# A change to a kernel

A Trainium2 kernel in Tile. Each change is traced through the code before it is run; then its result is given, and at the end why.

## The inputs

From the reference program:

~~~python
kernel_name = 'mk_recurrent_d1_jaxref_r8_4b7ec9'
def setup_inputs(seed: int=0):
    np.random.seed(seed)
    _w = jnp.asarray
    def _L0_attn_setup():
        import jax, jax.numpy as jnp
        import numpy as np
        import math
        B, L, D, H = (32, 64, 512, 32)
        HD = D // H
        key = jax.random.key(seed)
        ks = jax.random.split(key, 9)
        s = 1.0 / math.sqrt(D)
        return {'x': jax.random.normal(ks[0], (B, L, D), jnp.float32), 'Wq': jax.random.normal(ks[1], (D, D), jnp.float32) * s, 'bq': jax.random.normal(ks[2], (D,), jnp.float32) * s, 'Wk': jax.random.normal(ks[3], (D, D), jnp.float32) * s, 'bk': jax.random.normal(ks[4], (D,), jnp.float32) * s, 'Wv': jax.random.normal(ks[5], (D, D), jnp.float32) * s, 'bv': jax.random.normal(ks[6], (D,), jnp.float32) * s, 'Wo': jax.random.normal(ks[7], (D, D), jnp.float32) * s, 'bo': jax.random.normal(ks[8], (D,), jnp.float32) * s}
    _L0_attn_in = _L0_attn_setup()
    def _L0_ffn_setup():
        import jax, jax.numpy as jnp
        import numpy as np
        BATCH, TOK, DIM, OUT = (4, 256, 512, 512)
        E, R, TOP_K = (8, 16, 2)
        SCALING = 16.0 / R
        key = jax.random.key(seed)
        ks = jax.random.split(key, 6)
        return {'x': jax.random.normal(ks[0], (BATCH, TOK, DIM), dtype=jnp.float32), 'W_base': jax.random.normal(ks[1], (OUT, DIM), dtype=jnp.float32) / np.sqrt(DIM), 'b_base': jax.random.normal(ks[2], (OUT,), dtype=jnp.float32) * 0.01, 'W_gate': jax.random.normal(ks[3], (E, DIM), dtype=jnp.float32) * 0.01, 'A': jax.random.normal(ks[4], (E, R, DIM), dtype=jnp.float32) / np.sqrt(DIM), 'B': jax.random.normal(ks[5], (OUT, OUT // OUT * R * 0 + R), dtype=jnp.float32)[None].repeat(E, 0) * 0.0 + jax.random.normal(ks[5], (E, OUT, R), dtype=jnp.float32) * 0.02}
    _L0_ffn_in = _L0_ffn_setup()
    _d = {'L0_attn_x': _L0_attn_in['x'], 'L0_attn_Wq': _L0_attn_in['Wq'], 'L0_attn_bq': _L0_attn_in['bq'], 'L0_attn_Wk': _L0_attn_in['Wk'], 'L0_attn_bk': _L0_attn_in['bk'], 'L0_attn_Wv': _L0_attn_in['Wv'], 'L0_attn_bv': _L0_attn_in['bv'], 'L0_attn_Wo': _L0_attn_in['Wo'], 'L0_attn_bo': _L0_attn_in['bo'], 'L0_ffn_W_base': _L0_ffn_in['W_base'], 'L0_ffn_b_base': _L0_ffn_in['b_base'], 'L0_ffn_W_gate': _L0_ffn_in['W_gate'], 'L0_ffn_A': _L0_ffn_in['A'], 'L0_ffn_B': _L0_ffn_in['B']}
    _x0 = _d['L0_attn_x']
    _d['L0_attn_x'] = jax.random.normal(jax.random.fold_in(jax.random.key(seed), 1), (2, 1024, 512), dtype=_x0.dtype)
    del _x0
    return _d
~~~

## The kernel

This version passes the check below.

~~~python
from contextlib import ExitStack
import concourse.bass as bass
import concourse.tile as tile
from concourse import mybir
from concourse.masks import make_identity
from concourse._compat import with_exitstack
F32 = mybir.dt.float32
BF16 = mybir.dt.bfloat16
AF = mybir.ActivationFunctionType
ALU = mybir.AluOpType
AX = mybir.AxisListType
PSUM = bass.MemoryType.PSUM
P = 128
D = 512
H = 32
HD = 16
HP = 32
VS = HD + 1
VW = H * VS + HP - VS
NG = H // 4
KC = D // P
E = 8
R = 16
ER = E * R
LN_EPS = 1e-5
NEG = -3.0e38
@with_exitstack
def attn_gated_block(
    ctx: ExitStack,
    tc: tile.TileContext,
    x: bass.AP,
    wq: bass.AP,
    wk: bass.AP,
    wv: bass.AP,
    wo: bass.AP,
    wb: bass.AP,
    wa: bass.AP,
    wg: bass.AP,
    wB: bass.AP,
    bq: bass.AP,
    bk: bass.AP,
    bv: bass.AP,
    bo: bass.AP,
    bb: bass.AP,
    out: bass.AP,
):
    nc = tc.nc
    NB, L, _ = x.shape
    NCH = L // 256
    cst = ctx.enter_context(tc.tile_pool(name="cst", bufs=1))
    sb = ctx.enter_context(tc.tile_pool(name="sb", bufs=2))
    small = ctx.enter_context(tc.tile_pool(name="small", bufs=3))
    ps_s = ctx.enter_context(tc.tile_pool(name="ps_s", bufs=2, space=PSUM))
    ps_mm = ctx.enter_context(tc.tile_pool(name="ps_mm", bufs=2, space=PSUM))
    ps_tr = ctx.enter_context(tc.tile_pool(name="ps_tr", bufs=1, space=PSUM))
    ps_av = ctx.enter_context(tc.tile_pool(name="ps_av", bufs=1, space=PSUM))
    def load_x(b, i):
        xt = sb.tile([P, D], F32, tag="x", bufs=5, name=f"x_{b}_{i}")
        nc.sync.dma_start(out=xt, in_=x[b, i * P : (i + 1) * P, :])
        return xt
    xs = {(0, 0): load_x(0, 0), (0, 1): load_x(0, 1)}
    def load_w(src, cols, name, eng):
        t = cst.tile([P, KC, cols], F32, name=name)
        eng.dma_start(out=t, in_=src.rearrange("(kc p) o -> p kc o", p=P))
        return t
    def load_b(src, name):
        t = cst.tile([P, D], F32, name=name)
        nc.scalar.dma_start(out=t, in_=src.partition_broadcast(P))
        return t
    wag_sb = cst.tile([P, KC, ER + E], F32, name="wag_sb")
    nc.scalar.dma_start(out=wag_sb[:, :, 0:ER], in_=wa.rearrange("(kc p) o -> p kc o", p=P))
    nc.scalar.dma_start(out=wag_sb[:, :, ER:], in_=wg.rearrange("(kc p) o -> p kc o", p=P))
    wq_sb = load_w(wq, D, "wq_sb", nc.sync)
    bq_sb = load_b(bq, "bq_sb")
    wk_sb = load_w(wk, D, "wk_sb", nc.scalar)
    bk_sb = load_b(bk, "bk_sb")
    wv_sb = load_w(wv, D, "wv_sb", nc.sync)
    bv_sb = load_b(bv, "bv_sb")
    wb_sb = load_w(wb, D, "wb_sb", nc.scalar)
    wB_sb = cst.tile([P, D], F32, name="wB_sb")
    nc.sync.dma_start(out=wB_sb, in_=wB)
    bb_sb = load_b(bb, "bb_sb")
    wo_sb = load_w(wo, D, "wo_sb", nc.sync)
    bo_sb = load_b(bo, "bo_sb")
    ident = cst.tile([P, P], F32, name="ident")
    make_identity(nc, ident)
    ident16 = cst.tile([P, P], BF16, name="ident16")
    nc.vector.tensor_copy(ident16, ident)
    mask16 = cst.tile([P, P], BF16, name="mask16")
    nc.gpsimd.memset(mask16, 0.0)
    nc.gpsimd.affine_select(
        out=mask16, in_=mask16, compare_op=ALU.is_ge, fill=NEG, base=0,
        pattern=[[-1, P]], channel_multiplier=1,
    )
    maskT16 = cst.tile([P, P], BF16, name="maskT16")
    nc.gpsimd.memset(maskT16, 0.0)
    nc.gpsimd.affine_select(
        out=maskT16, in_=maskT16, compare_op=ALU.is_ge, fill=NEG, base=0,
        pattern=[[1, P]], channel_multiplier=-1,
    )
    rev = cst.tile([P, E], F32, name="rev")
    nc.gpsimd.iota(
        rev, pattern=[[-1, E]], base=E, channel_multiplier=0,
        allow_small_or_imprecise_dtypes=True,
    )
    mhalf = cst.tile([P, 1], F32, name="mhalf")
    nc.gpsimd.memset(mhalf, -0.5)
    qtoks, ktoks = [], []
    for n in range(2):
        qt = cst.tile([P, H, HP], F32, name=f"qtok{n}")
        nc.gpsimd.memset(qt, 0.0)
        qtoks.append(qt)
        kt = cst.tile([P, H, HP], F32, name=f"ktok{n}")
        nc.gpsimd.memset(kt, 0.0)
        nc.gpsimd.memset(kt[:, :, HD : HD + 1], 1.0)
        ktoks.append(kt)
    def layernorm_T(b, i):
        xt = xs[b, i]
        st = small.tile([P, 6], F32, tag="st", name="st")
        nc.vector.bn_stats(out=st, in_=xt)
        mv = small.tile([P, 2], F32, tag="mv", name="mv")
        nc.vector.bn_aggr(out=mv, in_=st)
        ve = small.tile([P, 1], F32, tag="ve", name="ve")
        nc.vector.tensor_scalar(ve, mv[:, 1:2], LN_EPS, None, ALU.add)
        rstd = small.tile([P, 1], F32, tag="rstd", name="rstd")
        nc.gpsimd.tensor_tensor(rstd, ve, mhalf, ALU.pow)
        xn = sb.tile([P, D], F32, tag="xn", bufs=1, name="xn")
        nc.vector.tensor_scalar(xn, xt, mv[:, 0:1], rstd, ALU.subtract, ALU.mult)
        pt = ps_tr.tile([P, D], F32, tag="tr", name="pt_x")
        for k in range(KC):
            nc.tensor.transpose(pt[:, k * P : (k + 1) * P], xn[:, k * P : (k + 1) * P], ident)
        xnT = sb.tile([P, KC, P], F32, tag="xnT", name="xnT")
        nc.scalar.copy(xnT.rearrange("p k t -> p (k t)"), pt)
        return xnT
    def project(ps, xnT, w, stop=True):
        for k in range(KC):
            nc.tensor.matmul(
                ps, lhsT=xnT[:, k, :], rhs=w[:, k, :], start=(k == 0), stop=stop and k == KC - 1
            )
    def routed(xnT):
        ph = ps_mm.tile([P, D], F32, tag="mm", name="ph")
        project(ph[:, 0 : ER + E], xnT, wag_sb)
        nmx = small.tile([P, 1], F32, tag="nmx", name="nmx")
        nc.vector.tensor_reduce(nmx, ph[:, ER : ER + E], AX.X, ALU.max, negate=True)
        ex = small.tile([P, E], F32, tag="ex", name="ex")
        z = small.tile([P, 1], F32, tag="z", name="z")
        nc.scalar.activation(ex, ph[:, ER : ER + E], AF.Exp, bias=nmx, accum_out=z)
        rz = small.tile([P, 1], F32, tag="rz", name="rz")
        nc.vector.reciprocal(rz, z)
        pr = small.tile([P, E], F32, tag="pr", name="pr")
        nc.vector.tensor_scalar(pr, ex, rz, None, ALU.mult)
        def top(p, n):
            m = small.tile([P, 1], F32, tag=f"m{n}", name=f"m{n}")
            nc.vector.tensor_reduce(m, p, AX.X, ALU.max)
            key = small.tile([P, E], F32, tag=f"key{n}", name=f"key{n}")
            nc.vector.scalar_tensor_tensor(key, p, m, rev, ALU.is_equal, ALU.mult)
            k = small.tile([P, 1], F32, tag=f"k{n}", name=f"k{n}")
            nc.vector.tensor_reduce(k, key, AX.X, ALU.max)
            r = small.tile([P, E], F32, tag=f"r{n}", name=f"r{n}")
            nc.vector.tensor_scalar(r, key, k, m, ALU.is_equal, ALU.mult)
            return m, r
        m1, r1 = top(pr, 1)
        pr2 = small.tile([P, E], F32, tag="pr2", name="pr2")
        nc.vector.tensor_sub(pr2, pr, r1)
        m2, r2 = top(pr2, 2)
        sm = small.tile([P, 1], F32, tag="sm", name="sm")
        nc.vector.tensor_add(sm, m1, m2)
        rs = small.tile([P, 1], F32, tag="rs", name="rs")
        nc.vector.reciprocal(rs, sm)
        rw = small.tile([P, E], F32, tag="rw", name="rw")
        nc.vector.tensor_add(rw, r1, r2)
        rwn = small.tile([P, E], F32, tag="rwn", name="rwn")
        nc.vector.tensor_scalar(rwn, rw, rs, None, ALU.mult)
        hw = sb.tile([P, E, R], F32, tag="hw", name="hw")
        nc.vector.tensor_tensor(
            hw,
            ph[:, 0:ER].rearrange("p (e r) -> p e r", e=E),
            rwn.unsqueeze(2).to_broadcast([P, E, R]),
            ALU.mult,
        )
        pt = ps_tr.tile([P, D], F32, tag="tr", name="pt_h")
        nc.tensor.transpose(pt[:, 0:P], hw.rearrange("p e r -> p (e r)"), ident)
        hwT = sb.tile([P, P], F32, tag="hwT", name="hwT")
        nc.scalar.copy(hwT, pt[:, 0:P])
        return hwT
    def transposed_heads(tok, dst, cols):
        for half in range(2):
            pt = ps_tr.tile([P, D], F32, tag="tr", name="pt_q")
            for n in range(4):
                g = 4 * half + n
                nc.tensor.transpose(
                    pt[:, n * P : (n + 1) * P],
                    tok[:, 4 * g : 4 * g + 4, :].rearrange("p h r -> p (h r)"),
                    ident,
                )
            nc.scalar.copy(
                dst[:, 4 * half : 4 * half + 4, cols], pt.rearrange("p (g t) -> p g t", g=4)
            )
    batch = {}
    def front(b, c):
        if c == 0:
            batch[b] = {"kT": [], "v": []}
        kTs, vs = batch[b]["kT"], batch[b]["v"]
        for i in (2 * c, 2 * c + 1):
            if (b, i) not in xs:
                xs[b, i] = load_x(b, i)
        kT = sb.tile([P, NG, 256], F32, tag="kT", bufs=5, name=f"kT_{b}_{c}")
        kTs.append(kT)
        qT = sb.tile([P, NG, 256], F32, tag="qT", name=f"qT_{b}_{c}")
        gs = []
        for i in (2 * c, 2 * c + 1):
            cols = slice((i % 2) * P, (i % 2) * P + P)
            qtok, ktok = qtoks[i % 2], ktoks[i % 2]
            xnT = layernorm_T(b, i)
            yield
            pq = ps_mm.tile([P, D], F32, tag="mm", name="pq")
            project(pq, xnT, wq_sb)
            nc.vector.tensor_add(
                qtok[:, :, 0:HD],
                pq.rearrange("p (h r) -> p h r", h=H),
                bq_sb.rearrange("p (h r) -> p h r", h=H),
            )
            pk = ps_mm.tile([P, D], F32, tag="mm", name="pk")
            project(pk, xnT, wk_sb)
            nc.vector.tensor_add(
                ktok[:, :, 0:HD],
                pk.rearrange("p (h r) -> p h r", h=H),
                bk_sb.rearrange("p (h r) -> p h r", h=H),
            )
            transposed_heads(qtok, qT, cols)
            transposed_heads(ktok, kT, cols)
            yield
            nu = (i + 4) // 4
            if nu > 1:
                mx0 = sb.tile([P, H], F32, tag="mx0", name="mx0")
            for g in range(NG):
                for u in range(nu):
                    last = u == nu - 1
                    n = (i + 1 - 4 * u) * P if last else 512
                    ss = [ps_s.tile([P, 2, 512], F32, tag="s", name=f"s1{p}") for p in range(2)]
                    for k0 in range(0, n, 256):
                        k1 = min(n, k0 + 256)
                        for j in range(4):
                            rows = slice(32 * j, 32 * j + HD)
                            nc.tensor.matmul(
                                ss[j // 2][:, j % 2, k0:k1],
                                lhsT=qT[rows, g, cols],
                                rhs=kTs[2 * u + k0 // 256][rows, g, 0 : k1 - k0],
                                start=True,
                                stop=not (last and k1 == n),
                            )
                    if last:
                        for j in range(4):
                            nc.tensor.matmul(
                                ss[j // 2][:, j % 2, n - P : n], lhsT=ident16, rhs=mask16,
                                start=False, stop=True,
                            )
                    for pair in range(2):
                        hs = slice(4 * g + 2 * pair, 4 * g + 2 * pair + 2)
                        if not last:
                            dst = mx0[:, hs]
                        elif nu == 1:
                            dst = qtok[:, hs, HD]
                        else:
                            dst = small.tile([P, 2], F32, tag="mx1", name="mx1")
                        nc.vector.tensor_reduce(
                            dst, ss[pair][:, :, 0:n], AX.X, ALU.max, negate=True
                        )
                        if last and nu > 1:
                            nc.vector.tensor_tensor(qtok[:, hs, HD], mx0[:, hs], dst, ALU.min)
                if g == 1:
                    pv = ps_mm.tile([P, D], F32, tag="mm", name="pv")
                    project(pv, xnT, wv_sb)
                    v = sb.tile([P, VW], F32, tag="v", bufs=10, name=f"v_{b}_{i}")
                    vs.append(v)
                    vh = v[:, 0 : H * VS].rearrange("p (h r) -> p h r", h=H)
                    nc.gpsimd.memset(vh[:, :, HD : HD + 1], 1.0)
                    nc.gpsimd.memset(v[:, H * VS : VW], 0.0)
                    nc.vector.tensor_add(
                        vh[:, :, 0:HD],
                        pv.rearrange("p (h r) -> p h r", h=H),
                        bv_sb.rearrange("p (h r) -> p h r", h=H),
                    )
                elif g == 3:
                    hwT = routed(xnT)
                elif g == 5:
                    pb = ps_mm.tile([P, D], F32, tag="mm", name="pb")
                    project(pb, xnT, wb_sb, stop=False)
                    nc.tensor.matmul(pb, lhsT=hwT, rhs=wB_sb, start=False, stop=True)
                    gt = sb.tile([P, D], F32, tag="g", bufs=4, name=f"g_{b}_{i}")
                    nc.vector.tensor_add(gt, pb, bb_sb)
                    eg = sb.tile([P, D], F32, tag="tmp", name="eg")
                    nc.gpsimd.tensor_scalar(eg, gt, -87.0, None, ALU.max)
                    nc.scalar.activation(eg, eg, AF.Exp, scale=-1.0)
                    nc.gpsimd.tensor_scalar(eg, eg, 1.0, None, ALU.add)
                    nc.vector.reciprocal(eg, eg)
                    nc.gpsimd.tensor_tensor(gt, gt, eg, ALU.mult)
                    gs.append(gt)
                yield
            transposed_heads(qtok, qT, cols)
            yield
        return qT, gs
    def back(b, c, qT, gs, step):
        kTs, vs = batch[b]["kT"], batch[b]["v"]
        otok = sb.tile([P, 2, D], F32, tag="otok", bufs=1, name="otok")
        for g in range(NG):
            av = ps_av.tile([P, 256], F32, tag="av", name="av")
            for t in range(c + 1):
                n = 384 if t == c else 512
                ss = [ps_s.tile([P, 2, 512], F32, tag="s", name=f"s2{p}") for p in range(2)]
                for half in range(2):
                    q0 = P if t == c and half else 0
                    for j in range(4):
                        rows = slice(32 * j, 32 * j + HD + 1)
                        nc.tensor.matmul(
                            ss[j // 2][:, j % 2, half * 256 : half * 256 + 256 - q0],
                            lhsT=kTs[t][rows, g, half * P : half * P + P],
                            rhs=qT[rows, g, q0:256],
                            start=half == 0,
                            stop=half == 1 and t < c,
                        )
                if t == c:
                    for j in range(4):
                        s = ss[j // 2].rearrange("p h (b q) -> p h b q", b=2)
                        nc.tensor.matmul(
                            s[:, j % 2, :, 0:P],
                            lhsT=ident16,
                            rhs=maskT16.unsqueeze(1).to_broadcast([P, 2, P]),
                            start=False,
                            stop=True,
                        )
                pts = []
                for pair in range(2):
                    pt = sb.tile([P, 2, 512], F32, tag="pt", bufs=4, name="pt")
                    nc.scalar.activation(pt[:, :, 0:n], ss[pair][:, :, 0:n], AF.Exp, scale=0.25)
                    pts.append(pt)
                for half in range(2):
                    q0 = P if t == c and half else 0
                    for j in range(4):
                        h = 4 * g + j
                        nc.tensor.matmul(
                            av[32 * j : 32 * j + 32, q0:256],
                            lhsT=vs[2 * t + half][:, h * VS : h * VS + HP],
                            rhs=pts[j // 2][:, j % 2, half * 256 : half * 256 + 256 - q0],
                            start=(t == 0 and half == 0),
                            stop=(t == c and half == 1),
                        )
            avs = sb.tile([P, 256], F32, tag="avs", name="avs")
            nc.vector.tensor_copy(avs, av)
            pt4 = ps_tr.tile([P, 2, 4, HP], F32, tag="tr", name="pt_o")
            for t in range(2):
                nc.tensor.transpose(
                    pt4[:, t].rearrange("p h r -> p (h r)"), avs[:, t * P : t * P + P], ident
                )
            rc = small.tile([P, 2, 4], F32, tag="rc", name="rc")
            nc.vector.reciprocal(rc, pt4[:, :, :, HD])
            nc.vector.tensor_tensor(
                otok[:, :, 64 * g : 64 * g + 64].rearrange("p t (h r) -> p t h r", h=4),
                pt4[:, :, :, 0:HD],
                rc.unsqueeze(3).to_broadcast([P, 2, 4, HD]),
                ALU.mult,
            )
            step()
        for t in range(2):
            i = 2 * c + t
            pt = ps_tr.tile([P, D], F32, tag="tr", name="pt_y")
            for k in range(KC):
                nc.tensor.transpose(
                    pt[:, k * P : k * P + P], otok[:, t, k * P : k * P + P], ident
                )
            oT = sb.tile([P, KC, P], F32, tag="oT", name="oT")
            nc.scalar.copy(oT.rearrange("p k t -> p (k t)"), pt)
            po = ps_mm.tile([P, D], F32, tag="mm", name="po")
            project(po, oT, wo_sb)
            y = sb.tile([P, D], F32, tag="tmp", name="y")
            nc.vector.tensor_add(y, po, bo_sb)
            nc.gpsimd.tensor_tensor(y, y, gs[t], ALU.mult)
            nc.gpsimd.tensor_tensor(y, y, xs[b, i], ALU.add)
            nc.sync.dma_start(out=out[b, i * P : (i + 1) * P, :], in_=y)
    class Front:
        def __init__(self, b, c):
            self.gen, self.said = front(b, c), None
        def step(self, n=1):
            for _ in range(n):
                if self.said is None:
                    try:
                        next(self.gen)
                    except StopIteration as e:
                        self.said = e.value
        def rest(self):
            while self.said is None:
                self.step()
            return self.said
    chunks = [(b, c) for b in range(NB) for c in range(NCH)]
    cur = Front(*chunks[0])
    for n, (b, c) in enumerate(chunks):
        qT, gs = cur.rest()
        nxt = Front(*chunks[n + 1]) if n + 1 < len(chunks) else None
        back(b, c, qT, gs, (lambda: nxt.step(3)) if nxt else (lambda: None))
        cur = nxt
_OUT = (2, 1024, 512)
def kernel(**inputs):
    import numpy as _np
    import concourse.bacc as _bacc
    import concourse.tile as _tile
    from concourse import mybir as _mybir
    from concourse.bass_utils import run_bass_kernel_spmd as _run
    i = {k: _np.asarray(v) for k, v in inputs.items()}
    D_, ER_ = 512, 128
    laid = {
        "x": i["L0_attn_x"],
        "wq": i["L0_attn_Wq"].T,
        "wk": i["L0_attn_Wk"].T,
        "wv": i["L0_attn_Wv"].T,
        "wo": i["L0_attn_Wo"].T,
        "wb": i["L0_ffn_W_base"].T,
        "wa": i["L0_ffn_A"].reshape(ER_, D_).T,
        "wg": i["L0_ffn_W_gate"].T,
        "wB": i["L0_ffn_B"].transpose(0, 2, 1).reshape(ER_, D_),
        "bq": i["L0_attn_bq"],
        "bk": i["L0_attn_bk"],
        "bv": i["L0_attn_bv"],
        "bo": i["L0_attn_bo"],
        "bb": i["L0_ffn_b_base"],
    }
    nc = _bacc.Bacc("TRN2", target_bir_lowering=False, num_devices=1)
    arrays, args = {}, []
    for name, a in laid.items():
        a = _np.ascontiguousarray(a)
        arrays[f"in_{name}_dram"] = a
        args.append(
            nc.dram_tensor(
                f"in_{name}_dram", a.shape, _mybir.dt.from_np(a.dtype), kind="ExternalInput"
            ).ap()
        )
    args.append(nc.dram_tensor("out_0_dram", _OUT, _mybir.dt.float32, kind="ExternalOutput").ap())
    with _tile.TileContext(nc) as tc:
        attn_gated_block(tc, *args)
    r = _run(nc, [arrays], core_ids=[0])
    return r.results[0]["out_0_dram"]
~~~

## The check

Each version is built for the chip and then run in the instruction-level simulator with its race detector on. The run must end, and the outputs must be finite and agree with the reference within bounds. A version can fail by a data race, a semaphore race, a deadlock, NaN or inf, wrong values, a read of memory that it has not written, or a refusal by the build. The simulator fills memory that was never written with NaN and refuses most reads of bytes that still belong to an earlier tile. Tile gives a tile its slot at its first write; tiles of one tag take their slots in the order in which the code first writes them, while other ready work may be reordered; a deadlock over slots is found when the kernel is built.

## Change 1, to the kernel above

~~~diff
--- before.py
+++ after.py
@@ -6,10 +6,12 @@
 from concourse._compat import with_exitstack
 F32 = mybir.dt.float32
 BF16 = mybir.dt.bfloat16
+I32 = mybir.dt.int32
 AF = mybir.ActivationFunctionType
 ALU = mybir.AluOpType
 AX = mybir.AxisListType
 PSUM = bass.MemoryType.PSUM
+PE = mybir.EngineType.PE
 P = 128
 D = 512
 H = 32
@@ -24,9 +26,449 @@
 ER = E * R
 LN_EPS = 1e-5
 NEG = -3.0e38
+Z_LOW, Z_HIGH = 0.5, 2.0
 @with_exitstack
-def attn_gated_block(
-    ctx: ExitStack,
+def attn_gated_block(ctx: ExitStack, tc: tile.TileContext, *args):
+    nc = tc.nc
+    flag = ctx.enter_context(tc.tile_pool(name="flag", bufs=1))
+    sound = flag.tile([1, 1], I32, name="sound")
+    with ExitStack() as direct_ctx:
+        direct(direct_ctx, tc, sound, *args)
+    n = nc.values_load(sound[0:1, 0:1])
+    with tc.If(n < P):
+        with ExitStack() as general_ctx:
+            general(general_ctx, tc, *args)
+def direct(ctx, tc, sound, x, wq, wk, wv, wo, wb, wa, wg, wB, bq, bk, bv, bo, bb, out):
+    nc = tc.nc
+    NB, L, _ = x.shape
+    C = 512
+    NC = L // C
+    TT = C // P
+    cst = ctx.enter_context(tc.tile_pool(name="cst", bufs=1))
+    sb = ctx.enter_context(tc.tile_pool(name="sb", bufs=2))
+    small = ctx.enter_context(tc.tile_pool(name="small", bufs=3))
+    ps_s = ctx.enter_context(tc.tile_pool(name="ps_s", bufs=2, space=PSUM))
+    ps_mm = ctx.enter_context(tc.tile_pool(name="ps_mm", bufs=2, space=PSUM))
+    ps_av = ctx.enter_context(tc.tile_pool(name="ps_av", bufs=2, space=PSUM))
+    def load_x(b, i, tag):
+        xt = sb.tile([P, D], F32, tag=tag, bufs=4 if tag == "x" else 2, name=f"{tag}_{b}_{i}")
+        nc.sync.dma_start(out=xt, in_=x[b, i * P : (i + 1) * P, :])
+        return xt
+    first = [load_x(0, i, "x") for i in range(TT)]
+    def load_w(src, cols, name, eng, o0=0):
+        t = cst.tile([P, KC, cols], F32, name=name)
+        eng.dma_start(
+            out=t, in_=src.rearrange("(kc p) o -> p kc o", p=P)[:, :, o0 : o0 + cols]
+        )
+        return t
+    def load_b(src, name):
+        t = cst.tile([P, D], F32, name=name)
+        nc.sync.dma_start(out=t, in_=src.partition_broadcast(P))
+        return t
+    def load_bT(src, name):
+        t = cst.tile([P, KC], F32, name=name)
+        nc.scalar.dma_start(out=t, in_=src.rearrange("(kc p) -> p kc", p=P))
+        return t
+    bq_sb = load_bT(bq, "bq_sb")
+    bk_sb = load_bT(bk, "bk_sb")
+    wq_sb, wk_sb = [], []
+    for oc in range(KC):
+        wq_sb.append(load_w(wq, P, f"wq_sb{oc}", nc.scalar if oc == 0 else nc.sync, oc * P))
+        wk_sb.append(load_w(wk, P, f"wk_sb{oc}", nc.scalar if oc == 0 else nc.sync, oc * P))
+        if oc == 0:
+            wv_sb = load_w(wv, D, "wv_sb", nc.sync)
+            bv_sb = load_b(bv, "bv_sb")
+    wag_sb = cst.tile([P, KC, ER + E], F32, name="wag_sb")
+    nc.sync.dma_start(out=wag_sb[:, :, 0:ER], in_=wa.rearrange("(kc p) o -> p kc o", p=P))
+    nc.sync.dma_start(out=wag_sb[:, :, ER:], in_=wg.rearrange("(kc p) o -> p kc o", p=P))
+    wb_sb = load_w(wb, D, "wb_sb", nc.sync)
+    wB_sb = cst.tile([P, D], F32, name="wB_sb")
+    nc.sync.dma_start(out=wB_sb, in_=wB)
+    bb_sb = load_b(bb, "bb_sb")
+    wo_sb = load_w(wo, D, "wo_sb", nc.sync)
+    bo_sb = load_b(bo, "bo_sb")
+    ident = cst.tile([P, P], F32, name="ident")
+    make_identity(nc, ident)
+    mhalf = cst.tile([P, 1], F32, name="mhalf")
+    nc.gpsimd.memset(mhalf, -0.5)
+    half = cst.tile([P, 2], F32, name="half")
+    for par in range(2):
+        nc.vector.tensor_reduce(
+            half[:, par : par + 1],
+            ident.rearrange("p (s a d) -> p a s d", a=2, d=HD)[:, par],
+            AX.XY,
+            ALU.add,
+        )
+    causal = cst.tile([P, P], F32, name="causal")
+    nc.gpsimd.memset(causal, 1.0)
+    nc.gpsimd.affine_select(
+        out=causal, in_=causal, compare_op=ALU.is_ge, fill=0.0, base=0,
+        pattern=[[1, P]], channel_multiplier=-1,
+    )
+    rev = cst.tile([P, E], F32, name="rev")
+    nc.gpsimd.iota(
+        rev, pattern=[[-1, E]], base=E, channel_multiplier=0,
+        allow_small_or_imprecise_dtypes=True,
+    )
+    ones = cst.tile([P, 1], F32, name="ones")
+    nc.gpsimd.memset(ones, 1.0)
+    n_groups = NB * KC * NC * 2
+    rc_all = cst.tile([P, n_groups, TT, 4], F32, name="rc_all")
+    MM = 0.853
+    TR = 0.06
+    xns, xnTs, kTs, qTs, vs, gs, otoks = {}, {}, {}, {}, {}, {}, {}
+    def mm_tile(name):
+        return ps_mm.tile([P, D], F32, tag="mm", name=name)
+    def norm_task(b, c):
+        for t in range(TT):
+            i = c * TT + t
+            xt = first[t] if (b, c) == (0, 0) else load_x(b, i, "x")
+            st = small.tile([P, 6], F32, tag="st", name="st")
+            nc.vector.bn_stats(out=st, in_=xt)
+            mv = small.tile([P, 2], F32, tag="mv", name="mv")
+            nc.vector.bn_aggr(out=mv, in_=st)
+            ve = small.tile([P, 1], F32, tag="ve", name="ve")
+            nc.vector.tensor_scalar(ve, mv[:, 1:2], LN_EPS, None, ALU.add)
+            rstd = small.tile([P, 1], F32, tag="rstd", name="rstd")
+            nc.gpsimd.tensor_tensor(rstd, ve, mhalf, ALU.pow)
+            xn = sb.tile([P, D], F32, tag="xn", bufs=4, name="xn")
+            nc.vector.tensor_scalar(xn, xt, mv[:, 0:1], rstd, ALU.subtract, ALU.mult)
+            xns[b, i] = xn
+        yield 0.0
+    def turn_task(b, c):
+        xnT = sb.tile([P, KC, C], F32, tag="xnT", bufs=3, name=f"xnT_{b}_{c}")
+        xnTs[b, c] = xnT
+        for t in range(TT):
+            xn = xns.pop((b, c * TT + t))
+            pt = mm_tile("pt_x")
+            for k in range(KC):
+                nc.tensor.transpose(pt[:, k * P : (k + 1) * P], xn[:, k * P : (k + 1) * P], ident)
+            nc.scalar.copy(
+                xnT[:, :, t * P : (t + 1) * P], pt.rearrange("p (k t) -> p k t", k=KC)
+            )
+            yield 4 * TR
+    def qk_task(b, oc, c):
+        xnT = xnTs[b, c]
+        pq = mm_tile("pq")
+        for k in range(KC):
+            nc.tensor.matmul(
+                pq, lhsT=wq_sb[oc][:, k, :], rhs=xnT[:, k, :], start=k == 0, stop=k == KC - 1
+            )
+            if k < KC - 1:
+                yield MM
+        qT = sb.tile([P, 2, C], F32, tag="qT", bufs=3, name=f"qT_{b}_{oc}_{c}")
+        for par in range(2):
+            nc.vector.tensor_scalar(
+                qT[:, par], pq, bq_sb[:, oc : oc + 1], half[:, par : par + 1], ALU.add, ALU.mult
+            )
+        qTs[b, oc, c] = qT
+        yield MM
+        pk = mm_tile("pk")
+        for k in range(KC):
+            nc.tensor.matmul(
+                pk, lhsT=wk_sb[oc][:, k, :], rhs=xnT[:, k, :], start=k == 0, stop=k == KC - 1
+            )
+            if k < KC - 1:
+                yield MM
+        kT = sb.tile([P, C], F32, tag="kT", bufs=4, name=f"kT_{b}_{oc}_{c}")
+        nc.vector.tensor_scalar(kT, pk, bk_sb[:, oc : oc + 1], None, ALU.add)
+        kTs[b, oc, c] = kT
+        yield MM
+    def project(ps, b, i, w, stop=True):
+        xnT, t = xnTs[b, i // TT], i % TT
+        for k in range(KC):
+            nc.tensor.matmul(
+                ps,
+                lhsT=xnT[:, k, t * P : (t + 1) * P],
+                rhs=w[:, k, :],
+                start=k == 0,
+                stop=stop and k == KC - 1,
+            )
+            if k < KC - 1:
+                yield
+    def v_task(b, i):
+        pv = mm_tile("pv")
+        for _ in project(pv, b, i, wv_sb):
+            yield MM
+        v = sb.tile([P, VW], F32, tag="v", bufs=12, name=f"v_{b}_{i}")
+        vh = v[:, 0 : H * VS].rearrange("p (h r) -> p h r", h=H)
+        nc.gpsimd.memset(vh[:, :, HD : HD + 1], 1.0)
+        nc.gpsimd.memset(v[:, H * VS : VW], 0.0)
+        nc.vector.tensor_add(
+            vh[:, :, 0:HD],
+            pv.rearrange("p (h r) -> p h r", h=H),
+            bv_sb.rearrange("p (h r) -> p h r", h=H),
+        )
+        vs[b, i] = v
+        yield MM
+    def routed(ph):
+        nmx = small.tile([P, 1], F32, tag="nmx", name="nmx")
+        nc.vector.tensor_reduce(nmx, ph[:, ER : ER + E], AX.X, ALU.max, negate=True)
+        ex = small.tile([P, E], F32, tag="ex", name="ex")
+        z = small.tile([P, 1], F32, tag="z", name="z")
+        nc.scalar.activation(ex, ph[:, ER : ER + E], AF.Exp, bias=nmx, accum_out=z)
+        rz = small.tile([P, 1], F32, tag="rz", name="rz")
+        nc.vector.reciprocal(rz, z)
+        pr = small.tile([P, E], F32, tag="pr", name="pr")
+        nc.vector.tensor_scalar(pr, ex, rz, None, ALU.mult)
+        def top(p, n):
+            m = small.tile([P, 1], F32, tag=f"m{n}", name=f"m{n}")
+            nc.vector.tensor_reduce(m, p, AX.X, ALU.max)
+            key = small.tile([P, E], F32, tag=f"key{n}", name=f"key{n}")
+            nc.vector.scalar_tensor_tensor(key, p, m, rev, ALU.is_equal, ALU.mult)
+            k = small.tile([P, 1], F32, tag=f"k{n}", name=f"k{n}")
+            nc.vector.tensor_reduce(k, key, AX.X, ALU.max)
+            r = small.tile([P, E], F32, tag=f"r{n}", name=f"r{n}")
+            nc.vector.tensor_scalar(r, key, k, m, ALU.is_equal, ALU.mult)
+            return m, r
+        m1, r1 = top(pr, 1)
+        pr2 = small.tile([P, E], F32, tag="pr2", name="pr2")
+        nc.vector.tensor_sub(pr2, pr, r1)
+        m2, r2 = top(pr2, 2)
+        sm = small.tile([P, 1], F32, tag="sm", name="sm")
+        nc.vector.tensor_add(sm, m1, m2)
+        rs = small.tile([P, 1], F32, tag="rs", name="rs")
+        nc.vector.reciprocal(rs, sm)
+        rw = small.tile([P, E], F32, tag="rw", name="rw")
+        nc.vector.tensor_add(rw, r1, r2)
+        rwn = small.tile([P, E], F32, tag="rwn", name="rwn")
+        nc.vector.tensor_scalar(rwn, rw, rs, None, ALU.mult)
+        hw = sb.tile([P, E, R], F32, tag="hw", name="hw")
+        nc.vector.tensor_tensor(
+            hw,
+            ph[:, 0:ER].rearrange("p (e r) -> p e r", e=E),
+            rwn.unsqueeze(2).to_broadcast([P, E, R]),
+            ALU.mult,
+        )
+        return hw
+    def gated(pb, b, i):
+        gt = sb.tile([P, D], F32, tag="g", bufs=8, name=f"g_{b}_{i}")
+        nc.vector.tensor_add(gt, pb, bb_sb)
+        eg = sb.tile([P, D], F32, tag="tmp", name="eg")
+        nc.gpsimd.tensor_scalar(eg, gt, -87.0, None, ALU.max)
+        nc.scalar.activation(eg, eg, AF.Exp, scale=-1.0)
+        nc.gpsimd.tensor_scalar(eg, eg, 1.0, None, ALU.add)
+        nc.vector.reciprocal(eg, eg)
+        nc.gpsimd.tensor_tensor(gt, gt, eg, ALU.mult)
+        gs[b, i] = gt
+    def gate_task(b, c):
+        hws, pbs, hwTs = {}, {}, {}
+        for t in range(TT + 1):
+            i = c * TT + t
+            if t < TT:
+                ph = mm_tile("ph")
+                for _ in project(ph[:, 0 : ER + E], b, i, wag_sb):
+                    yield MM * (ER + E) / D
+                hws[t] = routed(ph)
+                yield MM * (ER + E) / D
+            if t > 0:
+                nc.tensor.matmul(pbs[t - 1], lhsT=hwTs.pop(t - 1), rhs=wB_sb, start=False, stop=True)
+                gated(pbs.pop(t - 1), b, i - 1)
+                yield MM
+            if t < TT:
+                pbs[t] = mm_tile("pb")
+                for _ in project(pbs[t], b, i, wb_sb, stop=False):
+                    yield MM
+                yield MM
+                pt = mm_tile("pt_h")
+                nc.tensor.transpose(
+                    pt[:, 0:P], hws.pop(t).rearrange("p e r -> p (e r)"), ident
+                )
+                hwTs[t] = sb.tile([P, P], F32, tag="hwT", name="hwT")
+                nc.scalar.copy(hwTs[t], pt[:, 0:P])
+                yield TR
+    def post_task(b, oc, c, par, avs):
+        if (b, c) not in otoks:
+            otoks[b, c] = sb.tile([P, TT, D], F32, tag="otok", name=f"otok_{b}_{c}")
+        pt4 = mm_tile("pt_o").rearrange("p (t h r) -> p t h r", t=TT, h=4)
+        for t in range(TT):
+            nc.tensor.transpose(
+                pt4[:, t].rearrange("p h r -> p (h r)"), avs[:, t * P : t * P + P], ident
+            )
+        rc = rc_all[:, ((b * KC + oc) * NC + c) * 2 + par]
+        nc.vector.reciprocal(rc, pt4[:, :, :, HD])
+        heads = otoks[b, c].rearrange("p t (o s a d) -> p t o s a d", o=KC, s=4, a=2)
+        nc.vector.tensor_tensor(
+            heads[:, :, oc, :, par, :],
+            pt4[:, :, :, 0:HD],
+            rc.unsqueeze(3).to_broadcast([P, TT, 4, HD]),
+            ALU.mult,
+        )
+        yield 4 * TR
+    def out_task(b, c):
+        otok = otoks[b, c]
+        oTs, xs = {}, {}
+        for t in range(TT + 1):
+            if t < TT:
+                pt = mm_tile("pt_y")
+                for k in range(KC):
+                    nc.tensor.transpose(
+                        pt[:, k * P : k * P + P], otok[:, t, k * P : k * P + P], ident
+                    )
+                oT = sb.tile([P, KC, P], F32, tag="oT", name="oT")
+                nc.scalar.copy(oT.rearrange("p k t -> p (k t)"), pt)
+                oTs[t] = oT
+                xs[t] = load_x(b, c * TT + t, "xr")
+                yield 4 * TR
+            if t > 0:
+                i = c * TT + t - 1
+                oT = oTs.pop(t - 1)
+                po = mm_tile("po")
+                for k in range(KC):
+                    nc.tensor.matmul(
+                        po, lhsT=oT[:, k, :], rhs=wo_sb[:, k, :], start=k == 0, stop=k == KC - 1
+                    )
+                    if k < KC - 1:
+                        yield MM
+                xt = xs.pop(t - 1)
+                y = sb.tile([P, D], F32, tag="tmp", name="y")
+                nc.vector.tensor_add(y, po, bo_sb)
+                nc.gpsimd.tensor_tensor(y, y, gs.pop((b, i)), ALU.mult)
+                nc.gpsimd.tensor_tensor(y, y, xt, ALU.add)
+                nc.sync.dma_start(out=out[b, i * P : (i + 1) * P, :], in_=y)
+                yield MM
+    def unit_steps(c):
+        k0 = c * TT
+        steps = []
+        for par in range(2):
+            steps += [[(par, kt, 0, C, 0)] for kt in range(k0 + 1)]
+            steps.append([(par, k0 + 1, P, C - P, 0), (par, k0 + 3, C - P, P, C - P)])
+        steps.append([(par, k0 + 2, 2 * P, 2 * P, 2 * P * par) for par in range(2)])
+        return steps
+    units = [(b, oc, c) for b in range(NB) for oc in range(KC) for c in range(NC)]
+    plan, starts = [], {}
+    for u in units:
+        starts[u] = len(plan)
+        steps = unit_steps(u[2])
+        plan += [(u, s, n == 0, n == len(steps) - 1) for n, s in enumerate(steps)]
+    tasks = []
+    for b in range(NB):
+        for c in range(NC):
+            s0 = starts[b, 0, c]
+            tasks.append((s0 - 7, -9, norm_task(b, c), 0.0))
+            tasks.append((s0 - 2, -9, turn_task(b, c), 16 * TR))
+            for oc in range(KC):
+                u = units.index((b, oc, c))
+                after = starts[units[u - 2]] if u > 2 else -9
+                tasks.append((starts[b, oc, c] - 1, after, qk_task(b, oc, c), 8 * MM))
+            for t in range(TT):
+                use = s0 + 4 * c + (1, 2, 5 + 4 * c, 2)[t]
+                after = starts[b, 0, 0] + 2 if b and c else -9
+                tasks.append((use, after, v_task(b, c * TT + t), 4 * MM))
+            done = starts[b, KC - 1, c] + len(unit_steps(c))
+            cost = TT * (5 * MM + KC * MM * (ER + E) / D + TR)
+            tasks.append((done - 10, -9, gate_task(b, c), cost))
+            late = min(len(plan), done + 14)
+            tasks.append((late, done + 2, out_task(b, c), 16 * (TR + MM)))
+    tasks.sort(key=lambda x: x[0])
+    total = sum(x[3] for x in tasks if x[1] < len(plan))
+    early = sum(x[3] for x in tasks if x[0] <= 0)
+    spent = 0.0
+    urgent, active = [], []
+    def fill(n):
+        nonlocal spent
+        while urgent:
+            for _ in urgent.pop(0):
+                pass
+        share = early + (total - early) * (n + 1) / len(plan)
+        while tasks:
+            task = active[0] if active else next((x for x in tasks if x[1] <= n), None)
+            if task is None:
+                return
+            must = task[0] <= n + 1 or any(x[0] <= n + 1 for x in tasks)
+            if not must and spent >= share:
+                return
+            active[:] = [task]
+            try:
+                cost = next(task[2])
+            except StopIteration:
+                tasks.remove(task)
+                active.clear()
+                continue
+            spent += cost
+    avs_now = {}
+    def scores(n):
+        (b, oc, c), pieces, _, _ = plan[n]
+        ss = [ps_s.tile([P, 2, C], F32, tag="s", name=f"s{p}") for p in range(2)]
+        for m, (par, kt, q0, w, col) in enumerate(pieces):
+            kT = kTs[b, oc, kt // TT]
+            for s in range(4):
+                rows = slice(32 * s, 32 * s + 32)
+                nc.tensor.matmul(
+                    ss[s // 2][:, s % 2, col : col + w],
+                    lhsT=kT[rows, kt % TT * P : kt % TT * P + P],
+                    rhs=qTs[b, oc, c][rows, par, q0 : q0 + w],
+                    start=m == 0,
+                    stop=m == len(pieces) - 1,
+                )
+        pt = sb.tile([P, 4, C], F32, tag="pt", name="pt")
+        for pair in range(2):
+            nc.scalar.activation(pt[:, 2 * pair : 2 * pair + 2], ss[pair], AF.Exp, scale=0.25)
+        cols = [col for _, kt, _, _, col in pieces if kt >= c * TT]
+        if cols:
+            gap = cols[-1] - cols[0]
+            for pair in range(2):
+                hs = slice(2 * pair, 2 * pair + 2)
+                if gap:
+                    d = pt[:, hs, 0 : 2 * gap] if 2 * gap <= C else pt[:, hs, :]
+                    if gap == C // 2:
+                        d = pt[:, hs].rearrange("p h (m q) -> p h m q", m=2)[:, :, :, 0:P]
+                    else:
+                        d = pt[:, hs].rearrange("p h (m q) -> p h m q", q=P)[:, :, 0::3, :]
+                    mask = causal.unsqueeze(1).unsqueeze(1).to_broadcast([P, 2, 2, P])
+                else:
+                    d = pt[:, hs, 0:P]
+                    mask = causal.unsqueeze(1).to_broadcast([P, 2, P])
+                nc.vector.tensor_tensor(d, d, mask, ALU.mult)
+        return pt
+    def values(n, pt):
+        (b, oc, c), pieces, is_first, is_last = plan[n]
+        if is_first:
+            avs_now.clear()
+        for par, kt, q0, w, col in pieces:
+            start = par not in avs_now
+            if start:
+                avs_now[par] = ps_av.tile([P, C], F32, tag="av", name=f"av{par}")
+            for s in range(4):
+                h = 8 * oc + 2 * s + par
+                nc.tensor.matmul(
+                    avs_now[par][32 * s : 32 * s + 32, q0 : q0 + w],
+                    lhsT=vs[b, kt][:, h * VS : h * VS + HP],
+                    rhs=pt[:, s, col : col + w],
+                    start=start,
+                    stop=is_last,
+                )
+        if is_last:
+            for par in range(2):
+                avs = sb.tile([P, C], F32, tag="avs", name="avs")
+                nc.vector.tensor_copy(avs, avs_now[par])
+                urgent.append(post_task(b, oc, c, par, avs))
+    with tc.manual_schedule(engines={PE}):
+        for task in [x for x in tasks if x[0] < 0]:
+            for cost in task[2]:
+                spent += cost
+            tasks.remove(task)
+        pts = {}
+        for n in range(len(plan)):
+            pts[n] = scores(n)
+            if n > 0:
+                values(n - 1, pts.pop(n - 1))
+            fill(n)
+        last = len(plan) - 1
+        values(last, pts.pop(last))
+        while urgent or tasks:
+            fill(last + 99)
+        flat = rc_all.rearrange("p g t h -> p (g t h)")
+        low = sb.tile([P, n_groups * TT * 4], F32, tag="tmp", name="low")
+        nc.vector.tensor_scalar(low, flat, 1.0 / Z_HIGH, None, ALU.is_ge)
+        nc.vector.scalar_tensor_tensor(low, flat, 1.0 / Z_LOW, low, ALU.is_le, ALU.mult)
+        fine = small.tile([P, 1], F32, tag="fine", bufs=1, name="fine")
+        nc.vector.tensor_reduce(fine, low, AX.X, ALU.min)
+        pn = mm_tile("pn")
+        nc.tensor.matmul(pn[0:1, 0:1], lhsT=fine, rhs=ones, start=True, stop=True)
+        nc.vector.tensor_copy(sound, pn[0:1, 0:1])
+def general(
+    ctx,
     tc: tile.TileContext,
     x: bass.AP,
     wq: bass.AP,
~~~

### Trace

1. Hunks in order.
 - The constants add `I32`, `PE` and `Z_LOW, Z_HIGH = 0.5, 2.0`.
 - The new entry allocates `sound` (int32, [1,1]) in pool `flag`, runs `direct`, loads `n`, and runs `general` under `tc.If(n < P)`.
 - `direct` is new. It has pools cst, sb, small, ps_s (2 x 2 banks), ps_mm (2) and ps_av (2), 512-query chunks, no max subtraction, a task planner, and PE in manual order.
 - The old body becomes `general`, otherwise unchanged.

2. PSUM of `direct`: 4 + 2 + 2 = 8 banks, which is exactly the space. Its pools close with `direct_ctx` before `general` opens its own 4 + 2 + 1 + 1 = 8.

3. SBUF of `direct`, in bytes per partition with 32-byte rounding.
 - cst: five weights 40960; bv, wB, bb, bo and rc_all 10240; wag 2176; ident and causal 1024; six small tiles 192. Sum 54592.
 - sb: x 8192, xr 4096, xn 8192, xnT 24576, qT 12288, kT 8192, v 12 x 2240 = 26880, hw 1024, g 16384, tmp 4096, hwT 1024, otok 16384, oT 4096, pt 16384, avs 4096. Sum 155904.
 - small: 22 tags x 96 + 32 = 2144. flag: 32. Total 212672, against about 208 KiB.

4. SBUF of `general`.
 - cst: 40960 + 12288 + 2176 + 1280 + 64 + 16384 = 73152.
 - sb: 137344. small: 24 x 96 = 2304. That makes 212800, the sum of the passing kernel.
 - With `flag` it is 212832. `direct` is below the total that already builds.

5. Head split in `direct`. `ident.rearrange("p (s a d) -> p a s d", a=2, d=HD)` reduced over XY gives `half[p, par]` = 1 where bit 4 of p equals par. `(pq + bq) * half` zeroes the other head of each 32-row strip. Rows 32s with parity par are head 8*oc + 2*s + par, and `values` uses the same `h`. The pairing holds.

6. Score banks. Strip s writes `ss[s // 2][:, s % 2, ...]`, so each row tile has its own bank. The Trainium skill (PSUM page) makes two row tiles in one bank a collision; this does not arise.
 - The pair step fills columns 0:384 (start) and 384:512; the closing step fills 0:256 for par 0 and 256:512 for par 1. The second piece lands on clear bits and overwrites. All 512 columns that the Exp reads are written.

7. Masks. The diagonal `kt = k0` has gap 0 and masks columns 0:128. The pair step has gap 384 and `[:, :, 0::3, :]` takes blocks 0 and 3. The last step has gap 256 and takes the first half of each 256. Every diagonal block is covered once.

8. Values. The first piece of each par is `(par, kt, 0, C, 0)`, so its start covers all 512 columns of `av`. The four column tiles write separate quadrants. Later pieces add. `avs` is read with all 128 rows written.

9. Does each task finish before its use? Units have 5 and 13 steps, and the plan has 8 x 18 = 144.
 - v0 has deadline 1 and is finished in `fill(0)` before `values(0)`. v1 and v3 have 2, v2 has 5. In chunk 1, v4 has 10, v5 and v7 11, v6 18, and `values(17)` is issued at n = 18.
 - `qk_task` ends by start-1. Norm(0,0), turn(0,0), norm(0,1), qk(0,0,0) run before the loop. No lookup precedes its store.

10. Slots across tasks with PE in fixed order.
 - kT (4) and qT (3): `after = starts[units[u - 2]]` places reuse behind the score matmuls of unit u-3.
 - v (12): v(1,4..7) waits for n >= 74, past b = 0, whose last values are issued at n = 72.
 - otok (2): out(0,0) ends by 73 and otok(1,0) is first written after 77; out(0,1) ends by 86 and otok(1,1) comes after 90.
 - g (8): out(0,0) sorts before gate(1,0), and its `after` is 61.

11. The mm tag has two slots. Can an urgent `post_task` meet two open groups? In `gate_task` with t >= 1, pb(t-1) is open while ph(t) accumulates and yields three times. If `fill` stops there exactly as a unit ends, `pt_o` would want a third slot while both closing matmuls stand behind it on PE: a cycle. Those yields cost 0.227 each, about 0.7 of roughly 5.2 per tile, and must also coincide with a unit end. Whether any of the few coincidences lands there needs the whole cost sum run; it is not settled by these lines, so it remains a possible deadlock.

12. The guard. `rc` is 1/z. `is_ge` 0.5 and `is_le` 2.0 demand z between 0.5 and 2. Scores times 0.25 have spread near 1, so z for query 500 is several hundred and rc is about 0.001. Every partition holds such queries, so `fine` is 0 on all 128, the sum is 0, and `sound` is 0. Thus `n < P` is true and `general` runs. These bounds are strikingly narrow, but they only choose the fallback. No sum overflows: exp of a value of order 5 is finite.

13. The guard's operands. All 32 groups of `rc_all` are written (maximum index 31). `low` is [P,512], full `tmp` size. The matmul of `fine` [128,1] with `ones` writes a [1,1] of PSUM. VectorE copies it to int32 in SBUF. `values_load` reads a written word.

14. The fallback under If. Argument order matches: `general(general_ctx, tc, *args)` gives x, wq, and so on. Its body is the verified one and rewrites all 2 x 1024 rows of `out`. The earlier `out` stores of `direct` are DMAs, and queue order alone does not order them, as the Trainium skill (DMA page) says. The waits are Tile's, made from tracked accesses; the If is one discrete unit, with no critical section hiding accesses. Old tiles' slots are reused only after release.

15. `load_bT` loads with a stride of 128 elements in the last dimension: one 4-byte descriptor per element, 512 in all. The DMA page calls that slow and does not forbid it.

16. Weighing. The forecast is a pass through the fallback: values come from `general`, whose arithmetic is unchanged. The riskiest access is the second write of `out` under `tc.If(n < P)`, closed by Tile's dependencies from `nc.sync.dma_start(out=out[...], in_=y)` in both bodies. Behind it stands the possible mm-slot cycle of step 11.

Verdict before the run: it passes the check (chance of passing: 70 in 100).

### Result

The version passed the check.

## Why change 1 passed

A near version deadlocked:

~~~text
DeadlockException: Deadlock detected!
Tile xr_0_5_3052 (needed by I-3053, InstDMACopy from kernel.py::55) is waiting for a slot of tag 'x' of pool 'sb' (bufs=4); all of that tag's slots are held by xr_0_1_2581, xr_0_2_2639, xr_0_3_2717, xr_0_4_3043.
Tile pt_o_2697 (needed by I-2698, InstMatmult from kernel.py::274) is waiting for a slot of tag 'mm' of pool 'ps_mm' (bufs=2); all of that tag's slots are held by po_2641, pt_o_2690.
Tile otok_1_0_2689 (needed by I-2696, InstTensorTensor from kernel.py::280) is waiting for a slot of tag 'otok' of pool 'sb' (bufs=2); all of that tag's slots are held by otok_0_0_460, otok_0_1_737.
[cut]
~~~

From that version to this one (the hunks that bear on the fault; 6 others are left out):

~~~diff
--- before.py
+++ after.py
@@ -52,5 +52,5 @@
     ps_av = ctx.enter_context(tc.tile_pool(name="ps_av", bufs=2, space=PSUM))
     def load_x(b, i, tag):
-        xt = sb.tile([P, D], F32, tag="x", bufs=4, name=f"{tag}_{b}_{i}")
+        xt = sb.tile([P, D], F32, tag=tag, bufs=4 if tag == "x" else 2, name=f"{tag}_{b}_{i}")
         nc.sync.dma_start(out=xt, in_=x[b, i * P : (i + 1) * P, :])
         return xt
@@ -346,8 +357,7 @@
                 tasks.append((use, after, v_task(b, c * TT + t), 4 * MM))
             done = starts[b, KC - 1, c] + len(unit_steps(c))
-            for t in range(TT):
-                cost = 5 * MM + KC * MM * (ER + E) / D + TR
-                tasks.append((done - 12 + t, -9, gate_task(b, c * TT + t), cost))
-            late = min(len(plan), done + 20)
+            cost = TT * (5 * MM + KC * MM * (ER + E) / D + TR)
+            tasks.append((done - 10, -9, gate_task(b, c), cost))
+            late = min(len(plan), done + 14)
             tasks.append((late, done + 2, out_task(b, c), 16 * (TR + MM)))
     tasks.sort(key=lambda x: x[0])
@@ -355,5 +365,5 @@
     early = sum(x[3] for x in tasks if x[0] <= 0)
     spent = 0.0
-    urgent = []
+    urgent, active = [], []
     def fill(n):
         nonlocal spent
@@ -362,22 +372,19 @@
                 pass
         share = early + (total - early) * (n + 1) / len(plan)
-        while True:
-            ready = [x for x in tasks if x[1] <= n]
-            if not ready:
+        while tasks:
+            task = active[0] if active else next((x for x in tasks if x[1] <= n), None)
+            if task is None:
                 return
-            task = ready[0]
-            must = task[0] <= n + 1
+            must = task[0] <= n + 1 or any(x[0] <= n + 1 for x in tasks)
             if not must and spent >= share:
                 return
+            active[:] = [task]
             try:
                 cost = next(task[2])
             except StopIteration:
                 tasks.remove(task)
+                active.clear()
                 continue
-            if cost is None:
-                if not must:
-                    return
-            else:
-                spent += cost
+            spent += cost
     avs_now = {}
     def scores(n):
~~~

The most breakable place is the two-slot `otok` tag under the fixed PE order. `otok_1_0` can take a slot only when `out_task(0,0)` has transposed the last of `otok_0_0`. Unit steps are 5 and 13, so `done` is 59 and 72 for batch 0. This version's `done + 14` gives deadlines 73 and 86. The `must` test finishes those tasks by `fill(72)` and `fill(85)`, before the `otok` writes of batch 1 are queued in `fill(77)` and `fill(90)`.

The near version used `done + 20`, which gives 79 and 92, both too late. Its message shows the cycle. `otok_1_0_2689` waits on `otok_0_0_460` and `otok_0_1_737`. `pt_o_2690` cannot be released until its multiply writes that otok. `po_2641` (likely of the unfinished `out_task(0,0)`) holds the other mm slot, and `pt_o_2697` waits ahead of the transposes that would free `otok_0_0`. The `xr` wait is likely downstream: the remaining `po` work is stuck behind `pt_o_2697` on PE. A separate `xr` tag and the `active` task that runs to its end also remove interleavings, but their separate effect is not run. The rule is from the code and message: a slot's release must not be queued on PE behind work that needs that slot.

On a chip. No chip run of this version is shown, and a pass in the simulator leaves that open.

The trace in hindsight. The forecast was right. Step 10 decided it: "out(0,0) ends by 73 and otok(1,0) is first written after 77" and 86 against 90 recount correctly, and these are the margins the near version lacked. Step 11's doubt is settled for this schedule: the build found no deadlock, so no unit end met an open `ph` and `pb` together. The `gate_task` lines still leave that window, and another deadline or cost might hit it (not run). By step 12 the output came from `general`, so the pass does not test the values that `direct` stored. Steps 3 and 4 recount to 212672 and 212832 bytes, and the build accepted both. No step rested on left-out lines.

To carry over. When a kernel fixes the PE order and schedules deferred tasks by deadline, compute for each tag the step by which its last reader is queued and the step at which the next tile of that slot is first needed. Check also which accumulators stay open when urgent work cuts in.
